# A change to a kernel

A Trainium2 kernel in raw Bass. Each change is traced through the code before it is run; then its result is given, and at the end why.

## The inputs

From the reference program:

~~~python
kernel_name = 'mk_adj_preln_d2_adj_r2_85e8ca'
~~~

The reference program's inputs, by name, type and shape:

~~~text
x: float32 [32, 256, 256]
adj: float32 [32, 256, 256]
L0_gnn_W: float32 [256, 512]
L1_gnn_W1: float32 [512, 256]
L1_gnn_b1: float32 [512]
L1_gnn_gamma: float32 [512]
L1_gnn_beta: float32 [512]
L1_gnn_W2: float32 [256, 512]
L1_gnn_b2: float32 [256]
~~~

## The kernel

This version passes the check below.

~~~python
from contextlib import ExitStack
import concourse.bass as bass
from concourse import mybir
ALU = mybir.AluOpType
ACT = mybir.ActivationFunctionType
F32 = mybir.dt.float32
F32R = mybir.dt.float32r
P = 128
EPS_LN = 1e-5
EPS_DEG = 1e-6
SPREAD_FROM = 3
TINY = 1.1754944e-38
class Graph:
    def __init__(self, round_, off, total):
        self.round, self.off, self.total = round_, off, total
        self.slot, self.slot4 = off % 2, off % 4
        self.exists = not isinstance(round_, int) or 0 <= off < total
    def plus(self, n):
        return Graph(self.round, self.off + n, self.total)
    def index(self):
        return self.round * 4 + self.off
    def count(self, per, part=None):
        return self.round * (4 * per) + (per * self.off + (per if part is None else part))
    def dma_count(self):
        return self.round * 32 + 16 * (self.off // 2 + 1)
    def x_count(self):
        return self.round * 16 + 16 * (self.off // 4 + 1)
    def spread_count(self):
        return self.round * 32 + 16 * ((self.off - 1) // 2)
def gnn_two_layers_kernel(nc, x, xT, adjT, WabT, W1T, b1, gamma, beta, W2T, b2, out):
    B, N, F = x.shape
    O2 = WabT.shape[1]
    HID = W1T.shape[1]
    NC, HC = N // P, HID // P
    assert N == F == 2 * P and O2 == 2 * F and HID == 4 * P and B % 2 == 0
    x_v = x.rearrange("b (c p) f -> b p c f", p=P)
    xT_v = xT.rearrange("b (c p) n -> b p c n", p=P)
    adjT_v = adjT.rearrange("b (c p) n -> b p c n", p=P)
    out_v = out.rearrange("b (c p) f -> b p c f", p=P)
    mean_rows = [nc.dram_tensor(f"mean_rows{i}", [N], F32, kind="Internal").ap() for i in range(2)]
    with ExitStack() as ctx:
        def sb(name, shape, dt=F32):
            return ctx.enter_context(nc.sbuf_tensor(name, shape, dt))
        def sem(name):
            return ctx.enter_context(nc.semaphore(name))
        ident = sb("ident", [P, P])
        ones = sb("ones", [P, P])
        per_hidden = sb("per_hidden", [P, P])
        neg_half, neg_one, eps_ln = (sb(n, [P, NC]) for n in ("neg_half", "neg_one", "eps_ln"))
        WabT_raw = sb("WabT_raw", [P, NC, O2])
        W1T_raw = sb("W1T_raw", [P, NC, HID])
        W2T_raw = sb("W2T_raw", [P, HC, F])
        gamma_s = sb("gamma_s", [P, HC])
        beta_s = sb("beta_s", [P, HC])
        W2g = sb("W2g", [P, HC, F])
        gamma_n, w2_mean = sb("gamma_n", [P, HC]), sb("w2_mean", [P, F])
        W2c = sb("W2c", [P, HC, F])
        Wab_hi, Wab_lo = sb("Wab_hi", [P, NC, O2], F32R), sb("Wab_lo", [P, NC, O2], F32R)
        W1_hi, W1_lo = sb("W1_hi", [P, NC, HID], F32R), sb("W1_lo", [P, NC, HID], F32R)
        W2_hi, W2_lo = sb("W2_hi", [P, HC, F], F32R), sb("W2_lo", [P, HC, F], F32R)
        b1_bc = sb("b1_bc", [P, HID])
        b2_bc = sb("b2_bc", [P, NC, F])
        cb_bc = sb("cb_bc", [P, F])
        x_s = [sb(f"x_s{i}", [P, NC, F]) for i in range(4)]
        adjT_s = [sb(f"adjT_s{i}", [P, NC, N]) for i in range(2)]
        adj_hi, adj_lo = sb("adj_hi", [P, NC, N], F32R), sb("adj_lo", [P, NC, N], F32R)
        stats1, mv1 = sb("stats1", [P, NC, 6]), [sb(f"mv1_{i}", [P, NC, 2]) for i in range(2)]
        mean_bc = [sb(f"mean_bc{i}", [P, N]) for i in range(2)]
        ve1 = sb("ve1", [P, NC])
        rstd1 = [sb(f"rstd1_{i}", [P, NC]) for i in range(2)]
        xT_s = [sb(f"xT_s{i}", [P, NC, N]) for i in range(2)]
        zT = sb("zT", [P, NC, N])
        hT_hi = [sb(f"hT_hi{i}", [P, NC, N], F32R) for i in range(2)]
        hT_lo = [sb(f"hT_lo{i}", [P, NC, N], F32R) for i in range(2)]
        V_hi, V_lo = sb("V_hi", [P, NC, F + 2], F32R), sb("V_lo", [P, NC, F], F32R)
        Q1 = sb("Q1", [P, NC, F])
        deg, rdeg = sb("deg", [P, NC]), sb("rdeg", [P, NC])
        agg = sb("agg", [P, NC, F])
        x1 = sb("x1", [P, NC, F])
        stats2, mv2 = sb("stats2", [P, NC, 6]), sb("mv2", [P, NC, 2])
        ve2, nm2, rstd2, nmr2 = (sb(n, [P, NC]) for n in ("ve2", "nm2", "rstd2", "nmr2"))
        h2 = sb("h2", [P, NC, F])
        h2_hi, h2_lo = sb("h2_hi", [P, NC, F], F32R), sb("h2_lo", [P, NC, F], F32R)
        HT = sb("HT", [P, NC, N], F32R)
        cnt, cnt1, Be, Be_lo = (sb(n, [P, NC]) for n in ("cnt", "cnt1", "Be", "Be_lo"))
        Be_hi = sb("Be_hi", [P, NC], F32R)
        B_hi, B_lo = sb("B_hi", [P, NC, N + 2], F32R), sb("B_lo", [P, NC, N + 2], F32R)
        A_hi = [sb(f"A_hi{i}", [P, NC, N], F32R) for i in range(4)]
        A_lo = [sb(f"A_lo{i}", [P, NC, N], F32R) for i in range(4)]
        D, Drec = sb("D", [P, NC]), sb("Drec", [P, NC])
        Dn = [sb(f"Dn{i}", [P, NC]) for i in range(2)]
        uT_hi, uT_lo = sb("uT_hi", [P, NC, N], F32R), sb("uT_lo", [P, NC, N], F32R)
        g = sb("g", [P, NC, HID])
        gsum, nmean3, var3 = (sb(n, [P, NC]) for n in ("gsum", "nmean3", "var3"))
        squares = sb("squares", [P, NC, HID])
        ve3, rstd3 = sb("ve3", [P, NC]), sb("rstd3", [P, NC])
        gT_hi, gT_lo = sb("gT_hi", [P, NC, HC, P], F32R), sb("gT_lo", [P, NC, HC, P], F32R)
        q = sb("q", [P, NC, F])
        q_hi, q_lo = sb("q_hi", [P, NC, F], F32R), sb("q_lo", [P, NC, F], F32R)
        y = [sb(f"y{i}", [P, NC, F]) for i in range(2)]
        bank = [ctx.enter_context(nc.psum_tensor(f"bank{i}", [P, 512], F32)) for i in range(8)]
        def chunks(t):
            return t[:, :].rearrange("p (c n) -> p c n", c=NC)
        ps_uT, ps_y = chunks(bank[0]), chunks(bank[5])
        ps_mean1 = [bank[i][:, 0:N] for i in (6, 0, 2)]
        ps_R = [bank[1], bank[2]]
        ps_A = [bank[4], bank[7]]
        ps_w1 = [bank[5], bank[6]]
        ps_gT = [bank[c][:, :].rearrange("p (o n) -> p o n", o=HC) for c in (0, 1)]
        ps_q = [bank[7], bank[6]]
        ps_mean, ps_cb = bank[6][:, 0:F], bank[4][:, 0:F]
        def ps_QV(g):
            return [bank[3], bank[5]] if isinstance(g.round, int) and g.off == 1 else [bank[2], bank[3]]
        w1_loaded, w2_loaded, rows_loaded = map(sem, ("w1_loaded", "w2_loaded", "rows_loaded"))
        wab_loaded = [sem(f"wab_loaded{i}") for i in range(NC)]
        x_loaded = [sem(f"x_loaded{i}") for i in range(4)]
        mean_stored = [sem(f"mean_stored{i}") for i in range(2)]
        mean_spread = [sem(f"mean_spread{i}") for i in range(2)]
        xT_loaded = [sem(f"xT_loaded{i}") for i in range(2)]
        adj_loaded = [sem(f"adj_loaded{i}") for i in range(2)]
        y_stored = [sem(f"y_stored{i}") for i in range(2)]
        names = ("const_zeroed const_ready "
                 "wab_hi_ready wab_ready w1_hi_ready w1_ready w2_scaled w2_sums_ready w2_centred cb_summed cb_ready w2_mean_ready w2g_ready w2_hi_ready w2_ready "
                 "mean1_ready QV_ready R_ready A_ready uT_ready w1out_ready gT_ready q_ready y_ready "
                 "adj_hi_ready QV_copied uT_hi_ready B_hi_ready g_ready hT_hi_ready gT_hi_ready A_hi_ready "
                 "h2_ready q_hi_ready "
                 "V_lo_ready stats1_ready mv1_ready uT_lo_ready HT_ready cnt1_ready Be_ready Be_hi_ready Be_lo_ready y_done conv1_ready "
                 "B_lo_ready nmean3_ready var3_ready deg_ready rdeg_ready agg_ready gT_lo_ready x1_ready "
                 "stats2_ready mv2_ready hT_lo_ready A_lo_ready Drec_ready Dn_ready h2_hi_ready qf_ready "
                 "adj_lo_ready w_lo_ready ve1_ready rstd1_ready zT_ready ve3_ready rstd3_ready ve2_ready rstd2_ready "
                 "norm2_ready x1b_ready h2_lo_ready q_lo_ready ypart_ready").split()
        s = {n: sem(n) for n in names}
        (const_zeroed, const_ready,
         wab_hi_ready, wab_ready, w1_hi_ready, w1_ready, w2_scaled, w2_sums_ready, w2_centred, cb_summed, cb_ready, w2_mean_ready, w2g_ready, w2_hi_ready, w2_ready,
         mean1_ready, QV_ready, R_ready, A_ready, uT_ready, w1out_ready, gT_ready, q_ready, y_ready,
         adj_hi_ready, QV_copied, uT_hi_ready, B_hi_ready, g_ready, hT_hi_ready, gT_hi_ready, A_hi_ready,
         h2_ready, q_hi_ready,
         V_lo_ready, stats1_ready, mv1_ready, uT_lo_ready, HT_ready, cnt1_ready, Be_ready, Be_hi_ready, Be_lo_ready, y_done, conv1_ready,
         B_lo_ready, nmean3_ready, var3_ready, deg_ready, rdeg_ready, agg_ready, gT_lo_ready, x1_ready,
         stats2_ready, mv2_ready, hT_lo_ready, A_lo_ready, Drec_ready, Dn_ready, h2_hi_ready, qf_ready,
         adj_lo_ready, w_lo_ready, ve1_ready, rstd1_ready, zT_ready, ve3_ready, rstd3_ready, ve2_ready, rstd2_ready,
         norm2_ready, x1b_ready, h2_lo_ready, q_lo_ready, ypart_ready) = (s[n] for n in names)
        LOOP_FROM, LOOP_ROUNDS = 1, (B - 5) // 4
        def run(eng, step, fill):
            for part in fill:
                part()
            with eng.Fori(0, LOOP_ROUNDS) as r:
                for j in range(4):
                    step(Graph(r, LOOP_FROM + j, B))
            for b in range(LOOP_FROM + 4 * LOOP_ROUNDS, B + 1):
                step(Graph(0, b, B))
        g0, g1, g2, g3, g4 = (Graph(0, k, B) for k in range(5))
        block = ctx.enter_context(nc.Block())
        @block.sync
        def _(sp):
            def load_x(g):
                if g.plus(-4).exists:
                    sp.wait_ge(x1_ready, g.plus(-4).count(1))
                sp.dma_start(x_s[g.slot4][:, :, :], x_v[g.index()]).then_inc(x_loaded[g.slot4], 16)
            def load_xT(g):
                if g.plus(-2).exists:
                    sp.wait_ge(zT_ready, g.plus(-2).count(1))
                sp.dma_start(xT_s[g.slot][:, :, :], xT_v[g.index()]).then_inc(xT_loaded[g.slot], 16)
            def load_adj(g):
                if g.plus(-2).exists:
                    sp.wait_ge(w_lo_ready, g.plus(-2).count(1))
                sp.dma_start(adjT_s[g.slot][:, :, :], adjT_v[g.index()]).then_inc(adj_loaded[g.slot], 16)
            def store_means(g):
                sp.wait_ge(mv1_ready, g.count(1))
                sp.dma_start(mean_rows[g.slot].rearrange("(c p) -> p c", p=P), mv1[g.slot][:, :, 0],
                             allow_slow_non_contiguous=True).then_inc(mean_stored[g.slot], 16)
            def spread_means(g):
                sp.wait_ge(mean_stored[g.slot], g.spread_count())
                sp.dma_start(mean_bc[g.slot][:, :],
                             mean_rows[g.slot].partition_broadcast(P)).then_inc(mean_spread[g.slot], 16)
            def store_y(g):
                sp.wait_ge(y_done, g.count(1))
                sp.dma_start(out_v[g.index()], y[g.slot][:, :, :]).then_inc(y_stored[g.slot], 16)
            def step(b):
                done, far, next_ = b.plus(-1), b.plus(3), b.plus(4)
                if next_.exists:
                    load_x(next_)
                if far.exists:
                    load_xT(far)
                    load_adj(far)
                    spread_means(far)
                if done.exists:
                    store_y(done)
                if next_.exists:
                    store_means(next_)
            def fill():
                load_x(g0)
                load_xT(g0)
                for k in range(NC):
                    sp.dma_start(WabT_raw[:, k, :], WabT[k * P:(k + 1) * P, :]).then_inc(wab_loaded[k], 16)
                load_adj(g0)
                load_x(g1)
                load_xT(g1)
                sp.dma_start(W2T_raw[:, :, :], W2T.rearrange("(c p) o -> p c o", p=P)).then_inc(w2_loaded, 16)
                sp.dma_start(gamma_s[:, :], gamma).then_inc(w2_loaded, 16)
                sp.dma_start(beta_s[:, :], beta).then_inc(w2_loaded, 16)
                load_x(g2)
                sp.dma_start(W1T_raw[:, :, :], W1T.rearrange("(c p) o -> p c o", p=P)).then_inc(w1_loaded, 16)
                load_adj(g1)
                load_x(g3)
                sp.dma_start(b1_bc[:, :], b1.partition_broadcast(P)).then_inc(rows_loaded, 16)
                for c in range(NC):
                    sp.dma_start(b2_bc[:, c, :], b2.partition_broadcast(P)).then_inc(rows_loaded, 16)
                load_xT(g2)
                load_adj(g2)
                store_means(g3)
            run(sp, step, [fill, lambda: step(g0)])
            for k in (B - 2, B - 1):
                sp.wait_ge(y_stored[k % 2], Graph(0, k, B).dma_count())
        @block.gpsimd
        def _(pool):
            def constants():
                pool.memset(ident[:, :], 0.0).then_inc(const_zeroed, 1)
                pool.memset(ones[:, :], 1.0)
                pool.memset(per_hidden[:, :], 1.0 / HID)
                pool.memset(neg_half[:, :], -0.5)
                pool.memset(neg_one[:, :], -1.0)
                pool.memset(eps_ln[:, :], EPS_LN)
                pool.memset(V_hi[:, :, F:F + 2].bitcast(F32), 1.0)
                pool.memset(B_hi[:, :, N:N + 2].bitcast(F32), 0.0)
                pool.memset(B_lo[:, :, N:N + 2].bitcast(F32), 0.0).then_inc(const_zeroed, 1)
                pool.wait_ge(const_zeroed, 2)
                pool.affine_select(out=ident[:, :], in_=ident[:, :], compare_op=ALU.not_equal, fill=1.0,
                                   base=0, pattern=[[-1, P]], channel_multiplier=1).then_inc(const_ready, 1)
                pool.wait_ge(const_ready, 1)
            def w1_low():
                pool.wait_ge(w1_hi_ready, 1)
                for k in range(NC):
                    for o in range(2):
                        cols = slice(o * F, (o + 1) * F)
                        i = pool.tensor_tensor(W1_lo[:, k, cols], W1T_raw[:, k, cols], W1_hi[:, k, cols].bitcast(F32),
                                               ALU.subtract)
                i.then_inc(w1_ready, 1)
            def gamma_mean():
                pool.wait_ge(w2_loaded, 48)
                pool.tensor_tensor(gamma_n[:, :], gamma_s[:, :], per_hidden[:, 0:HC], ALU.mult).then_inc(w2_scaled, 1)
            def wab_low():
                pool.wait_ge(wab_hi_ready, 1)
                pool.tensor_tensor(Wab_lo[:, 0, :], WabT_raw[:, 0, :], Wab_hi[:, 0, :].bitcast(F32),
                                   ALU.subtract).then_inc(wab_ready, 1)
            def w2_centre(o):
                pool.tensor_tensor(W2c[:, o, :], W2g[:, o, :], w2_mean[:, :], ALU.subtract).then_inc(w2_centred, 1)
            def w2_low():
                pool.wait_ge(w2_hi_ready, 1)
                for o in range(HC):
                    i = pool.tensor_tensor(W2_lo[:, o, :], W2c[:, o, :], W2_hi[:, o, :].bitcast(F32), ALU.subtract)
                i.then_inc(w2_ready, 1)
            def B_low_first():
                pool.wait_ge(Be_lo_ready, 1)
                pool.tensor_tensor(B_lo[:, :, 0:N], HT[:, :, :].bitcast(F32),
                                   Be_lo[:, :].unsqueeze(2).to_broadcast([P, NC, N]), ALU.mult).then_inc(B_lo_ready, 1)
            def q_low(g):
                for c in range(NC):
                    pool.wait_ge(q_hi_ready, g.count(NC, c + 1))
                    pool.tensor_tensor(q_lo[:, c, :], q[:, c, :], q_hi[:, c, :].bitcast(F32),
                                       ALU.subtract).then_inc(q_lo_ready, 1)
            def norm2(g):
                pool.wait_ge(mv2_ready, g.count(1))
                pool.tensor_tensor(ve2[:, :], mv2[:, :, 1], eps_ln[:, :], ALU.add)
                pool.tensor_tensor(nm2[:, :], mv2[:, :, 0], neg_one[:, :], ALU.mult).then_inc(ve2_ready, 1)
                pool.wait_ge(ve2_ready, g.count(1))
                pool.tensor_tensor(rstd2[:, :], ve2[:, :], neg_half[:, :], ALU.pow).then_inc(rstd2_ready, 1)
                pool.wait_ge(rstd2_ready, g.count(1))
                pool.tensor_tensor(nmr2[:, :], nm2[:, :], rstd2[:, :], ALU.mult).then_inc(norm2_ready, 1)
            def adj_low(g):
                pool.wait_ge(adj_hi_ready, g.count(1))
                pool.tensor_tensor(adj_lo[:, :, :], adjT_s[g.slot][:, :, :], adj_hi[:, :, :].bitcast(F32),
                                   ALU.subtract).then_inc(adj_lo_ready, 1)
            def centre_xT(g):
                pool.wait_ge(xT_loaded[g.slot], g.dma_count())
                pool.wait_ge(mean_spread[g.slot], g.spread_count())
                pool.wait_ge(hT_lo_ready, g.plus(-1).count(1))
                pool.tensor_tensor(zT[:, :, :], xT_s[g.slot][:, :, :],
                                   mean_bc[g.slot][:, :].unsqueeze(1).to_broadcast([P, NC, N]),
                                   ALU.subtract).then_inc(zT_ready, 1)
            def rstd_1(g):
                if g.plus(-1).exists:
                    pool.wait_ge(rstd1_ready, g.plus(-1).count(1))
                pool.wait_ge(mv1_ready, g.count(1))
                pool.tensor_tensor(ve1[:, :], mv1[g.slot][:, :, 1], eps_ln[:, :], ALU.add).then_inc(ve1_ready, 1)
                pool.wait_ge(ve1_ready, g.count(1))
                if g.plus(-2).exists:
                    pool.wait_ge(V_lo_ready, g.plus(-2).count(NC))
                pool.tensor_tensor(rstd1[g.slot][:, :], ve1[:, :], neg_half[:, :], ALU.pow).then_inc(rstd1_ready, 1)
            def rstd_3(g):
                pool.wait_ge(var3_ready, g.count(1))
                pool.tensor_tensor(ve3[:, :], var3[:, :], eps_ln[:, :], ALU.add).then_inc(ve3_ready, 1)
                pool.wait_ge(ve3_ready, g.count(1))
                pool.tensor_tensor(rstd3[:, :], ve3[:, :], neg_half[:, :], ALU.pow).then_inc(rstd3_ready, 1)
            def w_low(g):
                pool.wait_ge(B_hi_ready, g.count(1))
                pool.tensor_tensor(B_lo[:, :, N:N + 1], adjT_s[g.slot][:, :, 0:1],
                                   B_hi[:, :, N:N + 1].bitcast(F32), ALU.subtract).then_inc(w_lo_ready, 1)
            def y_part(g):
                pool.wait_ge(x1_ready, g.count(1))
                if g.plus(-2).exists:
                    pool.wait_ge(y_stored[g.slot], g.plus(-2).dma_count())
                pool.tensor_tensor(y[g.slot][:, :, :], x1[:, :, :], b2_bc[:, :, :],
                                   ALU.add).then_inc(x1b_ready, 1)
                pool.wait_ge(x1b_ready, g.count(1))
                pool.wait_ge(h2_ready, g.count(1))
                pool.tensor_tensor(y[g.slot][:, :, :], y[g.slot][:, :, :], h2[:, :, :],
                                   ALU.add).then_inc(ypart_ready, 1)
            def step(b):
                done, first, ahead, far = b.plus(-1), b.plus(1), b.plus(2), b.plus(3)
                if done.exists:
                    q_low(done)
                if first.exists:
                    norm2(first)
                if ahead.exists:
                    adj_low(ahead)
                if far.exists:
                    centre_xT(far)
                    rstd_1(far)
                if b.exists:
                    rstd_3(b)
                if ahead.exists:
                    w_low(ahead)
                if first.exists:
                    y_part(first)
            def fill():
                constants()
                rstd_1(g0)
                wab_low()
                adj_low(g0)
                rstd_1(g1)
                gamma_mean()
                B_low_first()
                w_low(g0)
                w1_low()
                rstd_1(g2)
                norm2(g0)
                adj_low(g1)
                pool.wait_ge(w2g_ready, 1)
                pool.wait_ge(w2_mean_ready, 1)
                pool.wait_ge(h2_lo_ready, 1)
                w2_centre(0)
                w2_centre(1)
                w_low(g1)
                w2_centre(2)
                w2_centre(3)
                pool.wait_ge(rows_loaded, 16 * (1 + NC))
                y_part(g0)
                w2_low()
            run(pool, step, [fill, lambda: step(g0)])
        @block.scalar
        def _(act):
            def wab_high(k):
                act.wait_ge(wab_loaded[k], 16)
                act.activation(Wab_hi[:, k, :], WabT_raw[:, k, :], ACT.Copy).then_inc(wab_hi_ready, 1)
            def w1_high():
                act.wait_ge(w1_loaded, 16)
                act.activation(W1_hi[:, :, :], W1T_raw[:, :, :], ACT.Copy).then_inc(w1_hi_ready, 1)
            def mean_copy():
                act.wait_ge(w2_sums_ready, 1)
                act.activation(w2_mean[:, :], ps_mean, ACT.Copy).then_inc(w2_mean_ready, 1)
            def w2_scale():
                for o in range(HC):
                    i = act.activation(W2g[:, o, :], W2T_raw[:, o, :], ACT.Copy, scale=gamma_s[:, o:o + 1])
                i.then_inc(w2g_ready, 1)
            def w2_high():
                act.wait_ge(w2_centred, HC)
                act.activation(W2_hi[:, :, :], W2c[:, :, :], ACT.Copy).then_inc(w2_hi_ready, 1)
            def cb_copy():
                act.wait_ge(cb_summed, 1)
                act.activation(cb_bc[:, :], ps_cb, ACT.Copy).then_inc(cb_ready, 1)
            def V_high(g, c):
                act.wait_ge(rstd1_ready, g.count(1))
                act.wait_ge(QV_ready, g.count(NC, c + 1))
                act.activation(V_hi[:, c, 0:F], ps_QV(g)[c][:, F:2 * F], ACT.Copy,
                               scale=rstd1[g.slot][:, c:c + 1])
            def Q_copy(g, c):
                if isinstance(g.round, int) and g.off == 1:
                    act.wait_ge(agg_ready, g0.count(1))
                act.activation(Q1[:, c, :], ps_QV(g)[c][:, 0:F], ACT.Copy,
                               scale=rstd1[g.slot][:, c:c + 1]).then_inc(QV_copied, 1)
            def A_high(g, c):
                act.wait_ge(A_ready, g.count(NC, c + 1))
                act.activation(A_hi[g.slot4][:, c, :], ps_A[c][:, 0:N], ACT.Copy).then_inc(A_hi_ready, 1)
            def gT_high(g, c):
                act.wait_ge(gT_ready, g.count(NC, c + 1))
                act.activation(gT_hi[:, c, :, :], ps_gT[c], ACT.Copy).then_inc(gT_hi_ready, 1)
            def uT_high(g):
                act.wait_ge(uT_ready, g.count(1))
                act.activation(uT_hi[:, :, :], ps_uT, ACT.Copy).then_inc(uT_hi_ready, 1)
            def q_high(g, c):
                act.wait_ge(qf_ready, g.count(NC, c + 1))
                act.activation(q_hi[:, c, :], q[:, c, :], ACT.Copy).then_inc(q_hi_ready, 1)
            def hT_high(g):
                act.wait_ge(zT_ready, g.count(1))
                act.activation(hT_hi[g.slot][:, :, :], zT[:, :, :], ACT.Relu).then_inc(hT_hi_ready, 1)
            def relu_g(g_, c):
                act.wait_ge(conv1_ready, g_.count(NC, c + 1))
                act.activation(g[:, c, :], g[:, c, :], ACT.Relu, accum_out=gsum[:, c:c + 1]).then_inc(g_ready, 1)
            def adj_high(g):
                act.wait_ge(adj_loaded[g.slot], g.dma_count())
                if g.plus(-1).exists:
                    act.wait_ge(R_ready, g.plus(-1).count(NC))
                act.activation(adj_hi[:, :, :], adjT_s[g.slot][:, :, :], ACT.Copy).then_inc(adj_hi_ready, 1)
            def mean_3(g):
                act.wait_ge(g_ready, g.count(NC))
                act.activation(nmean3[:, :], gsum[:, :], ACT.Copy,
                               scale=-(HID ** -1.5)).then_inc(nmean3_ready, 1)
            def h_2(g):
                act.wait_ge(norm2_ready, g.count(1))
                for c in range(NC):
                    i = act.activation(h2[:, c, :], x1[:, c, :], ACT.Relu, scale=rstd2[:, c:c + 1],
                                       bias=nmr2[:, c:c + 1])
                i.then_inc(h2_ready, 1)
            def h2_high(g):
                act.wait_ge(h2_ready, g.count(1))
                act.activation(h2_hi[:, :, :], h2[:, :, :], ACT.Copy).then_inc(h2_hi_ready, 1)
            def squares_3(g_):
                act.wait_ge(nmean3_ready, g_.count(1))
                for c in range(NC):
                    i = act.activation(squares[:, c, :], g[:, c, :], ACT.Square, scale=HID ** -0.5,
                                       bias=nmean3[:, c:c + 1], accum_out=var3[:, c:c + 1])
                i.then_inc(var3_ready, 1)
            def B_high(g):
                act.wait_ge(Be_ready, g.count(1))
                if g.plus(-1).exists:
                    act.wait_ge(A_ready, g.plus(-1).count(NC))
                act.activation(B_hi[:, :, N:N + 1], adjT_s[g.slot][:, :, 0:1], ACT.Copy)
                for c in range(NC):
                    i = act.activation(B_hi[:, c, 0:N], HT[:, c, :].bitcast(F32), ACT.Copy, scale=Be[:, c:c + 1])
                i.then_inc(B_hi_ready, 1)
            def step(b):
                done, first, ahead, far = b.plus(-1), b.plus(1), b.plus(2), b.plus(3)
                if b.exists:
                    uT_high(b)
                if done.exists:
                    for c in range(NC):
                        q_high(done, c)
                elif b.exists:
                    w2_high()
                if b.exists:
                    for c in range(NC):
                        relu_g(b, c)
                if ahead.exists:
                    adj_high(ahead)
                if first.exists:
                    A_high(first, 0)
                    A_high(first, 1)
                if ahead.exists:
                    V_high(ahead, 0)
                    Q_copy(ahead, 0)
                if b.exists:
                    mean_3(b)
                if first.exists:
                    h_2(first)
                if b.exists:
                    gT_high(b, 0)
                    gT_high(b, 1)
                if ahead.exists:
                    V_high(ahead, 1)
                    Q_copy(ahead, 1)
                if first.exists:
                    h2_high(first)
                if far.exists:
                    hT_high(far)
                if b.exists:
                    squares_3(b)
                if ahead.exists:
                    B_high(ahead)
            def fill():
                wab_high(0)
                wab_high(1)
                hT_high(g0)
                adj_high(g0)
                V_high(g0, 0)
                Q_copy(g0, 0)
                B_high(g0)
                V_high(g0, 1)
                Q_copy(g0, 1)
                hT_high(g1)
                w1_high()
                mean_copy()
                adj_high(g1)
                A_high(g0, 0)
                A_high(g0, 1)
                V_high(g1, 0)
                Q_copy(g1, 0)
                w2_scale()
                h_2(g0)
                h2_high(g0)
                V_high(g1, 1)
                Q_copy(g1, 1)
                cb_copy()
                B_high(g1)
                hT_high(g2)
            run(act, step, [fill, lambda: step(g0)])
        @block.vector
        def _(dve):
            def wab_low():
                dve.wait_ge(wab_hi_ready, 2)
                dve.tensor_tensor(Wab_lo[:, 1, :], WabT_raw[:, 1, :], Wab_hi[:, 1, :].bitcast(F32),
                                  ALU.subtract).then_inc(wab_ready, 1)
            def low_half(ready, count, out_, whole, hi, lo_ready):
                dve.wait_ge(ready, count)
                dve.tensor_tensor(out_, whole, hi.bitcast(F32), ALU.subtract).then_inc(lo_ready, 1)
            def V_low(g, c):
                dve.wait_ge(QV_copied, g.count(NC, c + 1))
                dve.scalar_tensor_tensor(out=V_lo[:, c, :], in0=ps_QV(g)[c][:, F:2 * F],
                                         scalar=rstd1[g.slot][:, c:c + 1], in1=V_hi[:, c, 0:F].bitcast(F32),
                                         op0=ALU.mult, op1=ALU.subtract).then_inc(V_lo_ready, 1)
            def final_q(g, c):
                dve.wait_ge(q_ready, g.count(NC, c + 1))
                dve.scalar_tensor_tensor(out=q[:, c, :], in0=ps_q[c][:, 0:F], scalar=rstd3[:, c:c + 1],
                                         in1=cb_bc[:, :], op0=ALU.mult, op1=ALU.add).then_inc(qf_ready, 1)
            def conv1(g_, c):
                dve.wait_ge(w1out_ready, g_.count(NC, c + 1))
                dve.scalar_tensor_tensor(out=g[:, c, :], in0=ps_w1[c][:, :], scalar=Dn[g_.slot][:, c:c + 1],
                                         in1=b1_bc[:, :], op0=ALU.mult, op1=ALU.add).then_inc(conv1_ready, 1)
            def A_low(g, c):
                dve.wait_ge(A_hi_ready, g.count(NC, c + 1))
                dve.tensor_scalar(D[:, c:c + 1], ps_A[c][:, N:N + 1], TINY, None, ALU.max)
                dve.tensor_tensor(A_lo[g.slot4][:, c, :], ps_A[c][:, 0:N],
                                  A_hi[g.slot4][:, c, :].bitcast(F32), ALU.subtract).then_inc(A_lo_ready, 1)
            def D_rec(g):
                dve.wait_ge(A_lo_ready, g.count(NC))
                dve.reciprocal(Drec[:, :], D[:, :]).then_inc(Drec_ready, 1)
            def D_n(g):
                dve.wait_ge(Drec_ready, g.count(1))
                dve.scalar_tensor_tensor(out=Dn[g.slot][:, :], in0=D[:, :], scalar=TINY, in1=Drec[:, :],
                                         op0=ALU.is_gt, op1=ALU.mult).then_inc(Dn_ready, 1)
            def hT_low(g):
                dve.wait_ge(hT_hi_ready, g.count(1))
                dve.scalar_tensor_tensor(out=hT_lo[g.slot][:, :, :], in0=zT[:, :, :], scalar=0.0,
                                         in1=hT_hi[g.slot][:, :, :].bitcast(F32), op0=ALU.max,
                                         op1=ALU.subtract).then_inc(hT_lo_ready, 1)
            def centre_xT(g):
                dve.wait_ge(xT_loaded[g.slot], g.dma_count())
                dve.wait_ge(mean1_ready, g.count(1))
                if g.plus(-1).exists:
                    dve.wait_ge(hT_lo_ready, g.plus(-1).count(1))
                dve.tensor_tensor(zT[:, :, :], xT_s[g.slot][:, :, :],
                                  ps_mean1[g.off].unsqueeze(1).to_broadcast([P, NC, N]),
                                  ALU.subtract).then_inc(zT_ready, 1)
            def stats_1(g):
                if g.plus(-2).exists:
                    dve.wait_ge(rstd1_ready, g.plus(-2).count(1))
                dve.wait_ge(x_loaded[g.slot4], g.x_count())
                for c in range(NC):
                    i = dve.bn_stats(stats1[:, c, :], x_s[g.slot4][:, c, :])
                i.then_inc(stats1_ready, 1)
                dve.wait_ge(stats1_ready, g.count(1))
            def aggr_1(g):
                for c in range(NC):
                    i = dve.bn_aggr(mv1[g.slot][:, c, :], stats1[:, c, :])
                i.then_inc(mv1_ready, 1)
            def degrees(g):
                for c in range(NC):
                    dve.wait_ge(R_ready, g.count(NC, c + 1))
                    i = dve.tensor_scalar(deg[:, c:c + 1], ps_R[c][:, F:F + 1], EPS_DEG, None, ALU.max)
                i.then_inc(deg_ready, 1)
            def deg_rec(g):
                dve.wait_ge(deg_ready, g.count(1))
                dve.reciprocal(rdeg[:, :], deg[:, :]).then_inc(rdeg_ready, 1)
            def aggregate(g):
                dve.wait_ge(rdeg_ready, g.count(1))
                for c in range(NC):
                    i = dve.scalar_tensor_tensor(out=agg[:, c, :], in0=ps_R[c][:, 0:F], scalar=rdeg[:, c:c + 1],
                                                 in1=Q1[:, c, :], op0=ALU.mult, op1=ALU.add)
                i.then_inc(agg_ready, 1)
            def residual(g):
                dve.wait_ge(agg_ready, g.count(1))
                if g.plus(-1).exists:
                    dve.wait_ge(x1b_ready, g.plus(-1).count(1))
                dve.scalar_tensor_tensor(out=x1[:, :, :], in0=agg[:, :, :], scalar=0.0,
                                         in1=x_s[g.slot4][:, :, :], op0=ALU.max,
                                         op1=ALU.add).then_inc(x1_ready, 1)
            def stats_2(g):
                dve.wait_ge(x1_ready, g.count(1))
                for c in range(NC):
                    i = dve.bn_stats(stats2[:, c, :], x1[:, c, :])
                i.then_inc(stats2_ready, 1)
            def aggr_2(g):
                for c in range(NC):
                    i = dve.bn_aggr(mv2[:, c, :], stats2[:, c, :])
                i.then_inc(mv2_ready, 1)
            def H_T(g):
                dve.wait_ge(adj_loaded[g.slot], g.dma_count())
                if g.plus(-1).exists:
                    dve.wait_ge(A_ready, g.plus(-1).count(NC))
                for c in range(NC):
                    i = dve.tensor_scalar(HT[:, c, :], adjT_s[g.slot][:, c, :], 0.0, None, ALU.not_equal,
                                          ALU.add, accum_out=cnt[:, c:c + 1])
                i.then_inc(HT_ready, 1)
            def count_1(g):
                dve.wait_ge(HT_ready, g.count(1))
                dve.tensor_scalar(cnt1[:, :], cnt[:, :], 1.0, None, ALU.max).then_inc(cnt1_ready, 1)
            def B_e(g):
                dve.wait_ge(cnt1_ready, g.count(1))
                dve.reciprocal(Be[:, :], cnt1[:, :]).then_inc(Be_ready, 1)
            def Be_high(g):
                dve.wait_ge(Be_ready, g.count(1))
                dve.tensor_copy(Be_hi[:, :], Be[:, :]).then_inc(Be_hi_ready, 1)
            def Be_low(g):
                low_half(Be_hi_ready, g.count(1), Be_lo[:, :], Be[:, :], Be_hi[:, :], Be_lo_ready)
            def B_low(g):
                dve.wait_ge(Be_lo_ready, g.count(1))
                for c in range(NC):
                    i = dve.tensor_scalar(B_lo[:, c, 0:N], HT[:, c, :].bitcast(F32), Be_lo[:, c:c + 1], None, ALU.mult)
                i.then_inc(B_lo_ready, 1)
            def gT_low(g, c):
                low_half(gT_hi_ready, g.count(NC, c + 1), gT_lo[:, c, :, :], ps_gT[c], gT_hi[:, c, :, :], gT_lo_ready)
            def uT_low(g):
                low_half(uT_hi_ready, g.count(1), uT_lo[:, :, :], ps_uT, uT_hi[:, :, :], uT_lo_ready)
            def h2_low(g):
                low_half(h2_hi_ready, g.count(1), h2_lo[:, :, :], h2[:, :, :], h2_hi[:, :, :], h2_lo_ready)
            def final_y(g):
                dve.wait_ge(y_ready, g.count(1))
                dve.wait_ge(ypart_ready, g.count(1))
                for c in range(NC):
                    i = dve.scalar_tensor_tensor(out=y[g.slot][:, c, :], in0=ps_y[:, c, :],
                                                 scalar=Dn[g.slot][:, c:c + 1], in1=y[g.slot][:, c, :],
                                                 op0=ALU.mult, op1=ALU.add)
                i.then_inc(y_done, 1)
            def step(b):
                done, first, ahead, far, next_ = b.plus(-1), b.plus(1), b.plus(2), b.plus(3), b.plus(4)
                if first.exists:
                    B_low(first)
                if b.exists:
                    uT_low(b)
                if first.exists:
                    degrees(first)
                if done.exists:
                    dve.wait_ge(rstd3_ready, done.count(1))
                    final_q(done, 0)
                if first.exists:
                    deg_rec(first)
                if done.exists:
                    final_q(done, 1)
                if first.exists:
                    aggregate(first)
                if b.exists:
                    dve.wait_ge(Dn_ready, b.count(1))
                    conv1(b, 0)
                if first.exists:
                    residual(first)
                if b.exists:
                    conv1(b, 1)
                if first.exists:
                    stats_2(first)
                if first.exists:
                    dve.wait_ge(stats2_ready, first.count(1))
                if ahead.exists:
                    H_T(ahead)
                if first.exists:
                    aggr_2(first)
                if first.exists:
                    A_low(first, 0)
                if ahead.exists:
                    count_1(ahead)
                if b.exists:
                    gT_low(b, 0)
                if first.exists:
                    A_low(first, 1)
                if done.exists:
                    final_y(done)
                if b.exists:
                    gT_low(b, 1)
                if ahead.exists:
                    B_e(ahead)
                if next_.exists:
                    stats_1(next_)
                if first.exists:
                    h2_low(first)
                if next_.exists:
                    aggr_1(next_)
                if first.exists:
                    D_rec(first)
                if ahead.exists:
                    Be_high(ahead)
                    V_low(ahead, 0)
                if first.exists:
                    D_n(first)
                if ahead.exists:
                    Be_low(ahead)
                    V_low(ahead, 1)
                if far.exists:
                    hT_low(far)
            def fill():
                stats_1(g0)
                aggr_1(g0)
                centre_xT(g0)
                wab_low()
                hT_low(g0)
                stats_1(g1)
                aggr_1(g1)
                H_T(g0)
                count_1(g0)
                B_e(g0)
                Be_high(g0)
                Be_low(g0)
                V_low(g0, 0)
                centre_xT(g1)
                V_low(g0, 1)
                stats_1(g2)
                hT_low(g1)
                aggr_1(g2)
                degrees(g0)
                deg_rec(g0)
                aggregate(g0)
                residual(g0)
                stats_2(g0)
                dve.wait_ge(stats2_ready, 1)
                aggr_2(g0)
                stats_1(g3)
                aggr_1(g3)
                A_low(g0, 0)
                A_low(g0, 1)
                H_T(g1)
                count_1(g1)
                D_rec(g0)
                B_e(g1)
                h2_low(g0)
                D_n(g0)
                Be_high(g1)
                V_low(g1, 0)
                Be_low(g1)
                V_low(g1, 1)
                centre_xT(g2)
                B_low(g1)
                uT_low(g0)
                degrees(g1)
                deg_rec(g1)
                dve.wait_ge(rows_loaded, 16 * (1 + NC))
                dve.wait_ge(Dn_ready, 1)
                conv1(g0, 0)
                aggregate(g1)
                conv1(g0, 1)
                hT_low(g2)
                residual(g1)
                stats_2(g1)
                H_T(g2)
                dve.wait_ge(stats2_ready, 2)
                aggr_2(g1)
                A_low(g1, 0)
                count_1(g2)
                gT_low(g0, 0)
                A_low(g1, 1)
                gT_low(g0, 1)
                B_e(g2)
                stats_1(g4)
                h2_low(g1)
                aggr_1(g4)
                D_rec(g1)
                Be_high(g2)
                V_low(g2, 0)
                D_n(g1)
                Be_low(g2)
                V_low(g2, 1)
                hT_low(g3)
            run(dve, step, [fill])
        @block.tensor
        def _(pe):
            def product(out_, pairs):
                for n, (lhsT, rhs) in enumerate(pairs):
                    i = pe.matmul(out_[:, 0:rhs.shape[-1]], lhsT, rhs, start=n == 0, stop=n == len(pairs) - 1)
                return i
            def three(lhs_hi, lhs_lo, rhs_hi, rhs_lo):
                return [pair for k in range(NC)
                        for pair in ((lhs_hi(k), rhs_hi(k)), (lhs_hi(k), rhs_lo(k)), (lhs_lo(k), rhs_hi(k)))]
            def part(c):
                return slice(c * P, (c + 1) * P)
            def w2_sums():
                pe.wait_ge(w2_scaled, 1)
                product(ps_mean, [(gamma_n[:, o:o + 1].to_broadcast([P, P]), W2T_raw[:, o, :])
                                  for o in range(HC)]).then_inc(w2_sums_ready, 1)
            def cb_sum():
                pe.wait_ge(A_lo_ready, g0.count(NC, 1))
                product(ps_cb, [(beta_s[:, o:o + 1].to_broadcast([P, P]), W2T_raw[:, o, :])
                                for o in range(HC)]).then_inc(cb_summed, 1)
            def warm_up(n):
                for _ in range(n):
                    pe.transpose(bank[7][:, 0:P], ones[:, :], ident[:, :])
            def mean_row(g):
                pe.wait_ge(mv1_ready, g.count(1))
                if g.off == 2:
                    pe.wait_ge(agg_ready, g0.count(1))
                for c in range(NC):
                    i = pe.transpose(ps_mean1[g.off][:, part(c)], mv1[g.slot][:, c, 0:1].to_broadcast([P, P]),
                                     ident[:, :])
                i.then_inc(mean1_ready, 1)
            def uT(g):
                pe.wait_ge(h2_lo_ready, g.count(1))
                pe.wait_ge(A_lo_ready, g.count(NC))
                for f in range(NC):
                    i = product(ps_uT[:, f, :], three(
                        lambda k: h2_hi[:, k, part(f)], lambda k: h2_lo[:, k, part(f)],
                        lambda k: A_hi[g.slot4][:, k, :], lambda k: A_lo[g.slot4][:, k, :]))
                i.then_inc(uT_ready, 1)
            def R(g):
                pe.wait_ge(V_lo_ready, g.count(NC))
                pe.wait_ge(adj_lo_ready, g.count(1))
                if isinstance(g.round, int) and g.off == 1:
                    pe.wait_ge(zT_ready, g2.count(1))
                for c in range(NC):
                    product(ps_R[c], three(
                        lambda k: adj_hi[:, k, part(c)], lambda k: adj_lo[:, k, part(c)],
                        lambda k: V_hi[:, k, :], lambda k: V_lo[:, k, :])).then_inc(R_ready, 1)
            def A(g, c):
                if c == 0:
                    pe.wait_ge(B_lo_ready, g.count(1))
                    pe.wait_ge(w_lo_ready, g.count(1))
                    if isinstance(g.round, int) and g.off == 1:
                        pe.wait_ge(cb_ready, 1)
                product(ps_A[c], [
                    pair for e in range(NC) for pair in (
                        (HT[:, e, part(c)], B_hi[:, e, :]), (HT[:, e, part(c)], B_lo[:, e, :]))]
                        ).then_inc(A_ready, 1)
            def hidden(g):
                pe.wait_ge(uT_lo_ready, g.count(1))
                if not g.plus(-1).exists:
                    pe.wait_ge(w1_ready, 1)
                for c in range(NC):
                    if g.plus(-1).exists and c == 1:
                        pe.wait_ge(qf_ready, g.plus(-1).count(NC))
                    elif c == 1:
                        pe.wait_ge(w2_mean_ready, 1)
                    product(ps_w1[c], three(
                        lambda f: uT_hi[:, f, part(c)], lambda f: uT_lo[:, f, part(c)],
                        lambda f: W1_hi[:, f, :], lambda f: W1_lo[:, f, :])).then_inc(w1out_ready, 1)
            def y_out(g):
                pe.wait_ge(q_lo_ready, g.count(NC))
                if g.plus(1).exists:
                    pe.wait_ge(conv1_ready, g.plus(1).count(NC, 1))
                for c in range(NC):
                    i = product(ps_y[:, c, :], three(
                        lambda k: A_hi[g.slot4][:, k, part(c)], lambda k: A_lo[g.slot4][:, k, part(c)],
                        lambda k: q_hi[:, k, :], lambda k: q_lo[:, k, :]))
                i.then_inc(y_ready, 1)
            def g_transposed(g_):
                for c in range(NC):
                    pe.wait_ge(g_ready, g_.count(NC, c + 1))
                    if g_.plus(1).exists and c == 1:
                        pe.wait_ge(agg_ready, g_.plus(1).count(1))
                    for o in range(HC):
                        i = pe.transpose(ps_gT[c][:, o, :], g[:, c, part(o)], ident[:, :])
                    i.then_inc(gT_ready, 1)
            def QV(g):
                pe.wait_ge(hT_lo_ready, g.count(1))
                if g.plus(-1).exists and not (isinstance(g.round, int) and g.off == 1):
                    pe.wait_ge(agg_ready, g.plus(-1).count(1))
                for c in range(NC):
                    product(ps_QV(g)[c], three(
                        lambda f: hT_hi[g.slot][:, f, part(c)], lambda f: hT_lo[g.slot][:, f, part(c)],
                        lambda f: Wab_hi[:, f, :], lambda f: Wab_lo[:, f, :])).then_inc(QV_ready, 1)
            def q_raw(g):
                if not g.plus(-1).exists:
                    pe.wait_ge(w2_ready, 1)
                if g.plus(1).exists:
                    pe.wait_ge(A_lo_ready, g.plus(1).count(NC))
                for c in range(NC):
                    pe.wait_ge(gT_lo_ready, g.count(NC, c + 1))
                    product(ps_q[c], [
                        pair for o in range(HC) for pair in (
                            (gT_hi[:, c, o, :], W2_hi[:, o, :]), (gT_hi[:, c, o, :], W2_lo[:, o, :]),
                            (gT_lo[:, c, o, :], W2_hi[:, o, :]))]).then_inc(q_ready, 1)
            def step(b):
                done, first, ahead = b.plus(-1), b.plus(1), b.plus(2)
                if b.exists:
                    uT(b)
                if first.exists:
                    R(first)
                    A(first, 0)
                if b.exists:
                    hidden(b)
                if first.exists:
                    A(first, 1)
                if ahead.exists:
                    QV(ahead)
                if b.exists:
                    g_transposed(b)
                if done.exists:
                    y_out(done)
                if b.exists:
                    q_raw(b)
            def fill():
                pe.wait_ge(const_ready, 1)
                warm_up(28)
                mean_row(g0)
                warm_up(14)
                pe.wait_ge(wab_ready, 2)
                QV(g0)
                mean_row(g1)
                w2_sums()
                R(g0)
                A(g0, 0)
                A(g0, 1)
                QV(g1)
                mean_row(g2)
                cb_sum()
            run(pe, step, [fill, lambda: step(g0)])
def kernel(x, adj, L0_gnn_W, L1_gnn_W1, L1_gnn_b1, L1_gnn_gamma, L1_gnn_beta, L1_gnn_W2, L1_gnn_b2):
    import numpy as np
    import concourse.bacc as bacc
    from concourse.bass_utils import run_bass_kernel_spmd
    x = np.ascontiguousarray(x)
    F = x.shape[2]
    W = np.asarray(L0_gnn_W)
    arrays = {
        "x": x,
        "xT": np.ascontiguousarray(np.transpose(x, (0, 2, 1))),
        "adjT": np.ascontiguousarray(np.transpose(np.asarray(adj), (0, 2, 1))),
        "WabT": np.ascontiguousarray(W.reshape(W.shape[0], 2, F).transpose(2, 1, 0).reshape(F, -1)),
        "W1T": np.ascontiguousarray(np.asarray(L1_gnn_W1).T),
        "b1": np.ascontiguousarray(L1_gnn_b1),
        "gamma": np.ascontiguousarray(np.asarray(L1_gnn_gamma).reshape(-1, P).T),
        "beta": np.ascontiguousarray(np.asarray(L1_gnn_beta).reshape(-1, P).T),
        "W2T": np.ascontiguousarray(np.asarray(L1_gnn_W2).T),
        "b2": np.ascontiguousarray(L1_gnn_b2),
    }
    nc = bacc.Bacc("TRN2", target_bir_lowering=False, num_devices=1)
    args = [nc.dram_tensor(n, a.shape, mybir.dt.from_np(a.dtype), kind="ExternalInput").ap()
            for n, a in arrays.items()]
    args.append(nc.dram_tensor("out", x.shape, F32, kind="ExternalOutput").ap())
    gnn_two_layers_kernel(nc, *args)
    r = run_bass_kernel_spmd(nc, [arrays], core_ids=[0])
    return r.results[0]["out"]
~~~

## The check

Each version is built for the chip and then run in the instruction-level simulator with its race detector on. The run must end, and the outputs must be finite and agree with the reference within bounds. A version can fail by a data race, a semaphore race, a deadlock, NaN or inf, wrong values, a read of memory that it has not written, or a refusal by the build. The simulator fills memory that was never written with NaN and refuses most reads of bytes that still belong to an earlier tile.

## Change 1, to the kernel above

~~~diff
--- before.py
+++ after.py
@@ -655,34 +655,30 @@
                     aggr_2(first)
                 if first.exists:
                     A_low(first, 0)
+                    A_low(first, 1)
                 if ahead.exists:
                     count_1(ahead)
-                if b.exists:
-                    gT_low(b, 0)
-                if first.exists:
-                    A_low(first, 1)
-                if done.exists:
-                    final_y(done)
-                if b.exists:
-                    gT_low(b, 1)
-                if ahead.exists:
                     B_e(ahead)
                 if next_.exists:
                     stats_1(next_)
-                if first.exists:
-                    h2_low(first)
+                if ahead.exists:
+                    V_low(ahead, 0)
                 if next_.exists:
                     aggr_1(next_)
+                if b.exists:
+                    gT_low(b, 0)
+                    gT_low(b, 1)
                 if first.exists:
                     D_rec(first)
                 if ahead.exists:
                     Be_high(ahead)
-                    V_low(ahead, 0)
-                if first.exists:
+                    V_low(ahead, 1)
+                    Be_low(ahead)
+                if first.exists:
+                    h2_low(first)
                     D_n(first)
-                if ahead.exists:
-                    Be_low(ahead)
-                    V_low(ahead, 1)
+                if done.exists:
+                    final_y(done)
                 if far.exists:
                     hT_low(far)
             def fill():
~~~

### Trace

1. The diff touches only the vector engine's `step(b)`.
 - Hunk part one: `A_low(first, 1)` moves directly after `A_low(first, 0)` (bank 4, bank 7, `D`, `A_lo`, `A_lo_ready`).
 - Part two: `gT_low(b, 0/1)` moves after `aggr_1(next_)` (banks 0 and 1, `gT_lo`); `B_e(ahead)` now comes directly after `count_1(ahead)`.
 - Part three: `V_low(ahead, 0)` moves between `stats_1` and `aggr_1` (`V_lo`, `V_lo_ready`); `V_low(ahead, 1)` goes before `Be_low`.
 - Part four: `h2_low(first)` moves to after `Be_low`, directly before `D_n(first)` (`Dn[first.slot]`).
 - Part five: `final_y(done)` moves from before `gT_low(b, 1)` to after `D_n(first)` (bank 5, `y`, `Dn[done.slot]`).

2. `A_low(first, 1)` waits `A_hi_ready` at 2(b+1)+2, which needs tensor work `A(first, 1)`, queued after `hidden(b)`. Does `hidden(b)` need anything now later on the vector queue? It waits `uT_lo_ready` for b and, for c=1, `qf_ready` of b-1; both are earlier in the step. The scalar queue reaches `A_high(first, 1)` after `relu_g(b, 1)` (needing `conv1(b, 1)`, earlier) and `adj_high(ahead)` (needing `R(first)`). This closes.

3. Could `V_low(ahead, 0)` ahead of `gT_low(b, 0)` make a cycle? It waits for `Q_copy(ahead, 0)`, which follows `QV(ahead)`. `QV(ahead)` waits `hT_lo_ready` from the previous vector step and `agg_ready` of first, set earlier. `QV` precedes `g_transposed(b)` on the tensor queue, and `V_high(ahead, 0)` precedes `gT_high(b, 0)` on the scalar queue. No cycle. `V_low(ahead, 1)` needs `Q_copy(ahead, 1)`, behind `gT_high(b, 1)`; that needs `g_ready`, not `gT_lo_ready`. Closed.

4. Banks 0 and 1: `uT(b+1)` overwrites bank 0 and waits `h2_lo_ready` for b+1. `h2_low(first)` still comes after `gT_low(b, 0)`, so the bank is read by then. `R(b+2)` overwrites bank 1 after `V_lo_ready` reaches both chunks of ahead; `V_low(ahead, 1)` follows `gT_low(b, 1)`. Banks 4 and 7: `q_raw(b)` waits for both `A_low(first, ...)`, and next step's `A(b+2, 0)` waits `B_lo_ready`, incremented after them. These close.

5. Bank 5: `y_out(done)` writes it; next `hidden(b+1)` overwrites it after `uT_lo_ready` for b+1, incremented by a vector instruction later than `final_y(done)`. Closed. For progress, `y_part(first)` on the Pool queue waits `y_stored` of done, hence `final_y(done)`. `final_y(done)` waits `y_ready` (from `q_low(done)` and `conv1(b, 0)`) and the earlier `ypart_ready`. `hT_low(far)` needs `centre_xT(far)`, ahead of `y_part(first)` on Pool. No deadlock.

6. `Dn` has two buffers, indexed by `g.slot` = off % 2. Which graph owns the buffer when `final_y(done)` reads it? done = b-1, first = b+1: same parity. First vector step, b=1: done=0, slot 0; first=2, slot 0. `D_n(g2)` executes `dve.scalar_tensor_tensor(out=Dn[g.slot][:, :], ...)` on `Dn[0]`, and then `final_y(g0)` reads `scalar=Dn[g.slot][:, c:c + 1]`, again `Dn[0]`. Before the change the read came first. Middle trip b=4: `D_n(g5)` overwrites `Dn[1]`, then `final_y(g3)` reads `Dn[1]`. At b=B-1 and b=B first does not exist, so those steps are spared.

7. Is the new write-then-read at least ordered? `D_n` ends in `.then_inc(Dn_ready, 1)`, reaching 3 for graph 2. `final_y(g0)` waits only `y_ready` >= 1 and `ypart_ready` >= 1. The wait `dve.wait_ge(Dn_ready, b.count(1))` sits before `conv1(b, 0)` and reaches only 2 at b=1. The two semaphores come from the tensor and Pool queues, and neither increment depends on `D_n(g2)`. With `final_y` directly behind `D_n`, no semaphore joins them. The Trainium skill's VectorE page says the per-instruction drain does not make a same-engine read after write safe, and that a per-partition scalar operand written by the preceding instruction is read stale. That is this shape exactly, so the access is an unordered read-after-write.

8. Either value outcome matters: if the new value arrives, graph 0's contribution is scaled with graph 2's reciprocal denominator; stale data might be right by chance. The values may therefore be wrong as well, but the unordered pair exists on every schedule and is met at b=1.

9. Remaining places: `Be_low` after `V_low(ahead, 1)` still waits `Be_hi_ready`; `B_e` waits `cnt1_ready`; `aggr_1` relies on the wait inside `stats_1`; `D_rec` waits for both `A_lo_ready` increments, and `D_n` waits `Drec_ready`. All close.

10. Forecast: the moved `final_y(done)` reads `Dn[done.slot]` just after `D_n(first)` writes the same bytes, with no wait on `Dn_ready`. The race detector should stop on this first; wrong values through the clobbered buffer rank second.

Verdict before the run: it fails with a data race (chance of passing: 3 in 100).

### Result

The version failed with a data race.

~~~text
RaceCondition: Single-core race (core 0)
READ(Dn0) without proper synchronization with prior op WRITE(Dn0) which is DVE instruction #131, but this READ is only synchronized with DVE instructions through #127.
Prior Instruction I-1678 : DVE TensorScalarPtr wait:S[Drec_ready]>=R[DVE_tmp_1571] out=[dt.float32@Dn0_set:[[2, 128], [1, 2]]] in=[dt.float32@D_set:[[2, 128], [1, 2]], 0.000000000000000000000000000000000000011754944, dt.float32@Drec_set:[[2, 128], [1, 2]]] op0=AluOpType.is_gt reverse0=False op1=AluOpType.mult reverse1=False apply_transpose=False is_tensor_scalar_addr=False is_scalar_tensor_tensor=True is_tensor_tensor_scan=False negate_second_output=False  update:S[Dn_ready]++1
Current Instruction I-1681 : DVE TensorScalarPtr wait:S[ypart_ready]>=R[DVE_tmp_1590] out=[dt.float32@y0_set:[[512, 128], [1, 256]]] in=[dt.float32@bank5_set:[[512, 128], [1, 256]], dt.float32@Dn0_set:[[2, 128], [1, 1]], dt.float32@y0_set:[[512, 128], [1, 256]]] op0=AluOpType.mult reverse0=False op1=AluOpType.add reverse1=False apply_transpose=False is_tensor_scalar_addr=False is_scalar_tensor_tensor=True is_tensor_tensor_scan=False negate_second_output=False 
~~~

## Trying a fix

Steps 6 and 7 of the trace found this: the READ of `Dn0` by I-1681 is `final_y(g0)`, and DVE instruction #131, I-1678, is `D_n(g2)`, outside the #127 bound. A wait on `Dn_ready` would still deliver graph 2's value, so graph 0's read must finish before that overwrite.

~~~diff
--- before.py
+++ after.py
@@ -677,7 +677,9 @@
                 if first.exists:
                     h2_low(first)
-                    D_n(first)
                 if done.exists:
                     final_y(done)
+                if first.exists:
+                    dve.wait_ge(y_done, done.count(1))
+                    D_n(first)
                 if far.exists:
                     hT_low(far)
~~~

`final_y(done)` now reads its own reciprocal, and the wait for `y_done` holds `D_n(first)` until that read is complete. The semaphore is incremented just before, by an instruction that does not depend on `D_n(first)`, so no cycle arises. `Dn_ready` is first needed in the next step. Every vector step has b at least 1, so the count is valid. The remaining risk is a second fault among the other moved calls, which the race hid; their traced waits close. Chance of passing: 93 in 100.

The patched version passed the check.

The pass confirms that `final_y(done)` before `D_n(first)`, with the wait for `y_done`, is accepted; the patched version was not run on a chip. The patch cures the fault. It gives up the place of `D_n(first)` ahead of `final_y(done)`, so `D_n(first)` cannot start until `final_y(done)` has finished. The reordering without the wait was not run, so the need for the wait is not proven.

## Why change 1 failed

The rule is that a reader of a two-slot buffer must finish before the graph two ahead writes its slot. It comes from `self.slot = off % 2` with `done` at b-1 and `first` at b+1. Before the change `final_y(done)` stood ahead of `D_rec(first)`, and `D_n(first)` waits for `Drec_ready`.

A chip would be harmed too (not run). The VectorE page says a scalar operand written by the preceding op can be read stale, and that one intervening DVE op removes this. Chunk 0 might thus keep the old, right value, while chunk 1 would take the overwritten one.

The trace in hindsight. Steps 6 and 7 decided the case and hold. The message does not print the trip, but counting the vector instructions from the start of `fill()` makes `D_n(g2)` at b=1 the 131st and `Be_high(g3)`, on which `Be_low(g3)` waits, the 127th, so the pair is the one at b=1. The wrong values of step 8 were not seen, because the detector stopped first; in the patched version the read comes before the overwrite, so that second fault is absent. The failing run did not settle the deadlock questions closed in steps 2, 3 and 5 for later trips; the patched version, with the other moves kept, ran to its end.

To carry over. When a consumer is moved later in a software-pipelined step, compute which graph owns each rotating buffer it reads at the new place, scalar operands included. A writer two graphs ahead shares a two-slot buffer, and a wait for that writer would then only fix the order of reading the wrong graph's value.
